# A change to a kernel

A Trainium2 kernel in raw Bass. Each change is traced through the code before it is run; then its result is given, and at the end why.

## The inputs

From the reference program:

~~~python
kernel_name = 'mk_early_fusion_embed_d1_tok_img256_r4_a2ace6'
~~~

The reference program's inputs, by name, type and shape:

~~~text
x: float32 [8, 64, 64, 64]
x_txt: int32 [8, 128]
L0_tok_Wq: float32 [64, 64]
L0_tok_bq: float32 [64]
L0_tok_Wk: float32 [64, 64]
L0_tok_bk: float32 [64]
L0_tok_Wv: float32 [64, 64]
L0_tok_bv: float32 [64]
L0_tok_Wo: float32 [64, 64]
L0_tok_bo: float32 [64]
L0_txt_shared_embedding: float32 [12504, 64]
L0_txt_hash_weights_table: float32 [25000, 2]
L0_attn_Wf: float32 [64, 512]
L0_attn_Uf: float32 [128, 512]
L0_attn_bf: float32 [512]
L0_attn_Wb: float32 [64, 512]
L0_attn_Ub: float32 [128, 512]
L0_attn_bb: float32 [512]
L0_attn_Wd: float32 [256, 512]
L0_attn_Ud: float32 [128, 512]
L0_attn_bd: float32 [512]
L0_attn_Wo: float32 [128, 64]
L0_attn_bo: float32 [64]
L0_ffn_attention_mask: float32 [8, 1, 1, 1024]
L0_ffn_wr: float32 [64, 1]
L0_ffn_br: float32 [1]
L0_ffn_w1: float32 [64, 256]
L0_ffn_b1: float32 [256]
L0_ffn_w2: float32 [256, 64]
L0_ffn_b2: float32 [64]
~~~

## The kernel

This version passes the check below. Parts that the changes do not touch are left out, as marked.

~~~python
from contextlib import ExitStack
import concourse.bass as bass
from concourse import mybir
F32 = mybir.dt.float32
F16 = mybir.dt.float16
BF16 = mybir.dt.bfloat16
I32 = mybir.dt.int32
ALU = mybir.AluOpType
ACT = mybir.ActivationFunctionType
AX = mybir.AxisListType
B, D, W = 8, 64, 64
GS, NH = 8, 8
T_IMG, T_TXT = (W // GS) ** 2, 128
T = T_IMG + T_TXT
HID = 128
PAIRS = B // 2
STRIPS = W // GS
SC = GS * B
TOK = T * B
CH_T = 16
CC = CH_T * B
CHUNKS = T // CH_T
TXT_CHUNKS = T_TXT // CH_T
IMG_CHUNKS = T_IMG // CH_T
HALF = T // 2
KEEP = max(1, int(0.5 * T)) - 1
EPS = 1e-5
HASH_P, HASH_M, HASH_IC = 100003, 12500, 4
HASH_A = (12345, 20011)
HASH_B = (6789, 54321)
VOCAB = 25000
# ... lines 32 to 37 stand in the diff
NEG = -30000.0
ROOT_MAGIC = float(0x5f3759df)
GELU_C, GELU_S = 0.044715, 0.7978845608028654
PA = {}
_at = 0
# ... lines 43 to 49 stand in the diff
PA_FIRST = PA["Uf"][0]
# ... lines 51 to 57 stand in the diff
def build(nc, x, ids, table, hashw, packa, packb, out):
    with ExitStack() as ctx:
        def sb(name, shape, dt=F32):
            return ctx.enter_context(nc.sbuf_tensor(name, shape, dt))
        def psum(name):
            return ctx.enter_context(nc.psum_tensor(name, [128, 512], F32))
        def sem(name):
            return ctx.enter_context(nc.semaphore(name))
        ca = sb("ca", [128, PA_N])
        cb = sb("cb", [65, PB_N])
        def A(name, rows=128):
            return ca[0:rows, PA[name][0]:PA[name][1]]
        def Bc(name, rows=D):
            return cb[0:rows, PB[name][0]:PB[name][1]]
# ... lines 72 to 98 left out
        hidx = sb("hidx", [128, 2 * B], I32)
        widx = sb("widx", [128, B], I32)
        emb = sb("emb", [128, 2, B, D])
# ... lines 102 to 127 stand in the diff
        sq = sb("sq", [D, CC])
        cen = sb("cen", [D, CC])
        var, var_nh, rstd, rt, ru, three_half = [sb(n, [128, 1]) for n in ("var", "var_nh", "rstd", "rt", "ru", "three_half")]
# ... lines 131 to 147 left out
        zA, zB, p_small, p_a, p_b, p_x0, p_x1, p_t = [psum(n) for n in (
            "zA", "zB", "p_small", "p_a", "p_b", "p_x0", "p_x1", "p_t")]
        p_x = [p_x0, p_x1]
# ... lines 151 to 183 stand in the diff
            return wcol[:, 8 * j:8 * j + 8].rearrange("p (o b) -> p o b", o=1).broadcast_to([HALF, n, B])
        def tb(ap):
# ... lines 186 to 196 left out
        def _(sp):
# ... lines 198 to 211 left out
            store(sp, 0)
            store(sp, 2)
# ... lines 214 to 229 stand in the diff
                done[0] += 1
                ins.then_inc(S["hash"], 1)
                pool.wait_ge(S["hash"], done[0])
# ... lines 233 to 259 left out
            pool.tensor_copy(hidx[:, :], hp[:, :]).then_inc(S["hidx"], 1)
            pool.tensor_scalar(widx[:, :], idf[:, :], float(VOCAB - 1), None, ALU.min).then_inc(S["hidx"], 1)
# ... lines 262 to 272 left out
            wd = [0]
            def w_(ins):
                wd[0] += 1
                ins.then_inc(S["weights"], 1)
            def settle():
                pool.wait_ge(S["weights"], wd[0])
            def g_block(ap, n):
                return ap.rearrange("p (n c) -> p n c", n=n)[:, :, 0:128]
            pool.wait_ge(s_cl, 16)
            pool.wait_ge(s_cb, 16)
# ... lines 283 to 291 stand in the diff
            w_(pool.tensor_scalar(A("Wo"), A("Wo"), 1.0 / H_SCALE, None, ALU.mult))
# ... lines 293 to 312 stand in the diff
            pool.wait_ge(S["txt"], 2)
            pool.tensor_tensor(txt[:, :, :], emb[:, 0, :, :], emb[:, 1, :, :], ALU.add).then_inc(S["txt"], 1)
            def each(ap):
                return ap[:, :].rearrange("p (b o) -> p b o", o=1).broadcast_to([128, B, D])
            pool.wait_ge(S["tsum"], 1)
            pool.tensor_scalar(tmean[:, :], tmean[:, :], 1.0 / D, None, ALU.mult).then_inc(S["tmean"], 1)
            pool.wait_ge(S["tmean"], 1)
            pool.tensor_tensor(txtn[:, :, :], txt[:, :, :], each(tmean), ALU.subtract).then_inc(S["tcen"], 1)
            pool.wait_ge(S["tcen"], 1)
            pool.tensor_tensor(txt_sq[:, :, :], txtn[:, :, :], txtn[:, :, :], ALU.mult).then_inc(S["tsq"], 1)
            pool.wait_ge(S["tseed"], 1)
            for r in range(3):
                for m, (o, a, b, op) in enumerate(((tr1, troot, troot, ALU.mult), (tr2, tr1, tv_nh, ALU.mult),
# ... lines 326 to 332 stand in the diff
            def newton(k):
                pool.wait_ge(S["vseed"], k + 1)
# ... lines 335 to 343 left out
            pool.tensor_tensor(tb(tie[1]), tb(equal[1]), earlier(0, HALF), ALU.mult).then_inc(S["pool_beats"], 1)
        @block.tensor
# ... lines 346 to 358 stand in the diff
                if not first:
                    pe.wait_ge(xt_copied[e], (3 - 2 * e) * m)
# ... lines 361 to 364 left out
            def query(m):
                pe.wait_ge(S["qsum"], m + 1)
                mm(p_small[:, 0:32], A("wq"), qsum[:, bass.ds(m * 32, 32)]).then_inc(S["qp_mm"], 1)
# ... lines 368 to 398 left out
            def context(n):
                pe.wait_ge(S["y"], n + 1)
# ... lines 401 to 406 stand in the diff
                last.then_inc(S["o_mm"], 1)
            def strips(n, u, first):
# ... lines 409 to 433 left out
            pe.wait_ge(S["h1"], STRIPS - 2)
            context(STRIPS - 2)
            pe.wait_ge(xt_copied[0], 3 * STRIPS)
            pe.wait_ge(xt_copied[1], STRIPS)
            pe.wait_ge(S["txt"], 3)
            for b in range(B):
                last = pe.transpose(p_x[b // 4][0:D, (b % 4) * 128:(b % 4) * 128 + 128], txt[:, b, :], A("ident"))
# ... lines 441 to 449 stand in the diff
                    last = mm(p_t[:, k * CC:k * CC + CC], rcol[:, k:k + 1].broadcast_to([128, 128]), A("ident"))
                last.then_inc(S["bc_mm"], 1)
            probs_out(STRIPS - 1)
            pe.wait_ge(s_cb, 16)
            pe.wait_ge(S["h1"], 2 * EARLY)
            centre(0, EARLY)
            attn_out(STRIPS - 2)
            pixel_sums(STRIPS - 1, 1, None)
            pe.wait_ge(S["sq"], 1)
            variances(0, EARLY)
# ... lines 460 to 551 stand in the diff
            def mlp(u, k):
                if u == 1:
                    mm(p_t[0:D, 0:CC], A("Wo"), hist[:, :]).then_inc(S["f_mm"], 1)
                elif u == 2:
                    pe.wait_ge(S["h2"], k + 1)
                    mm(p_small[:, 0:CC], Bc("center"), h2[:, :]).then_inc(S["fcen"], 1)
                elif u == 3:
                    pe.wait_ge(S["fsq"], k + 1)
                    mm(p_a[:, 0:1], sq[:, :], Bc("mean")[:, 0:1]).then_inc(S["fvar"], 1)
# ... lines 561 to 567 left out
                elif u == 9:
                    mm(p_a[:, 256:256 + CC], Bc("wr", 65), xn[:, :]).then_inc(S["r_mm"], 1)
# ... lines 570 to 572 left out
                elif u == 12:
                    mm(p_x1[:, 0:CC], A("w2b"), ug[:, 128:256], start=False).then_inc(S["y2_mm"], 1)
                elif u == 13:
                    pe.wait_ge(S["bt"], k + 1)
                    pe.wait_ge(S["at"], k + 1)
# ... lines 578 to 589 stand in the diff
                for b in range(B):
                    last = pe.transpose(p_t[0:HALF, 256 + 8 * hf + b:256 + 8 * hf + b + 1], rivals[:, hf, :, b],
                                        A("ident", 1)[:, 0:1])
                last.then_inc(S["wc_mm"], 1)
            dec_body(0, False)
# ... lines 595 to 601 stand in the diff
                    rival_weights(1)
            pe.wait_ge(S["ab"], CHUNKS)
# ... lines 604 to 611 left out
        def _(act):
# ... lines 613 to 634 left out
            def sums(n):
                act.wait_ge(S["y_mm"], n + 1)
                act.wait_ge(S["rsum"], n + 1)
                for j in range(4):
                    last = act.activation(yrow[:, j * 128:j * 128 + 128], zA[:, j * 128:j * 128 + 128], ACT.Copy,
                                          scale=rsum[:, j:j + 1])
# ... lines 641 to 669 left out
            def squares(q, c0, c1):
                act.wait_ge(S["cen"], q)
# ... lines 672 to 678 stand in the diff
            act.copy(tcols[:, 4:8, :], p_x1[0:D, :].rearrange("d (b t) -> d b t", b=4)).then_inc(S["tt_copy"], 1)
# ... lines 680 to 724 stand in the diff
                    act.activation(sq[:, :], p_small[0:D, 0:CC], ACT.Square).then_inc(S["fsq"], 1)
                    act.copy(cen[:, :], p_small[0:D, 0:CC]).then_inc(S["cenc"], 1)
                elif u == 7:
                    act.wait_ge(S["u_mm"], 2 * k + 2)
                    act.activation(usq[:, :], p_b[:, 0:256], ACT.Square).then_inc(S["usq"], 1)
                elif u == 8:
                    act.wait_ge(S["r_mm"], k + 1)
                    act.copy(wrow[:, bass.ds(k * CC, CC)], p_a[:, 256:256 + CC]).then_inc(S["wrow"], 1)
                elif u == 9:
                    act.wait_ge(S["uin2"], k + 1)
                    act.activation(uth[:, :], uin2[:, :], ACT.Tanh, scale=GELU_S).then_inc(S["uth"], 1)
                elif u == 12:
                    act.wait_ge(S["ab_mm"], k + 1)
# ... lines 738 to 744 stand in the diff
            with act.Fori(1, CHUNKS) as k:
                dec_body(k, True)
            for u in range(CH_T):
                mlp(u, CHUNKS - 1)
            store(act, 1)
# ... lines 750 to 758 stand in the diff
                for p in range(PAIRS):
                    last = v.tensor_reduce(qsum[:, bass.ds(m * 32 + p * GS, GS)],
# ... lines 761 to 792 left out
            def tokens(n, o=zB):
                v.wait_ge(S["o_mm"], n + 1)
                v.tensor_scalar(h1T[:, bass.ds(n * SC, SC)].rearrange("d (g p e) -> d e p g", p=PAIRS, e=2),
                                o[0:D, 0:64].rearrange("d (e p g) -> d e p g", e=2, p=PAIRS),
                                Bc("bo"), None, ALU.add).then_inc(S["h1"], 1)
# ... lines 798 to 812 left out
            v.tensor_scalar(A("wq"), A("wq"), 1.0 / (GS * GS), None, ALU.mult).then_inc(S["wq"], 1)
# ... lines 814 to 827 left out
                v.tensor_reduce(tvar[:, :], txt_sq[:, :, :], AX.X, ALU.add).then_inc(S["tvar"], 1)
                v.wait_ge(S["tvar"], 1)
                v.tensor_scalar(tvar[:, :], tvar[:, :], 1.0 / D, EPS, ALU.mult, ALU.add).then_inc(S["tvar"], 1)
# ... lines 831 to 837 left out
            v.wait_ge(S["txt"], 3)
            v.tensor_reduce(tmean[:, :], txt[:, :, :], AX.X, ALU.add).then_inc(S["tsum"], 1)
            strips(STRIPS - 2, 0, 0, True, text_variances)
            v.wait_ge(S["tt_mm"], 1)
            v.tensor_copy(tcols[:, 0:4, :], p_x0[0:D, :].rearrange("d (b t) -> d b t", b=4)).then_inc(S["tt_copy"], 1)
            rd = [0]
            def r_(ins):
                rd[0] += 1
# ... lines 846 to 856 stand in the diff
                r_(v.tensor_scalar(rcol[:, c].bitcast(I32), rtmp[:, c].bitcast(I32), -1.0, ROOT_MAGIC, ALU.mult, ALU.add))
                root()
            def root_better(c0, c1):
# ... lines 860 to 864 left out
                r_(v.scalar_tensor_tensor(rcol[:, c], rtmp[:, c], 1.5, rcol[:, c], ALU.add, ALU.mult))
                root()
# ... lines 867 to 919 stand in the diff
            enc_body(CHUNKS - 1, False)
            v.wait_ge(S["lat"], 1)
            v.scalar_tensor_tensor(zc[:, :].rearrange("p (g b) -> p g b", g=4), p_t[:, 0:32].rearrange("p (g b) -> p g b", g=4),
# ... lines 923 to 931 stand in the diff
            v.tensor_tensor(zcs[1][:, :], zc[:, :], zcs[0][:, :], ALU.subtract).then_inc(S["zcs"], 1)
            def mlp(u, k):
                if u == 0:
                    v.wait_ge(S["f_mm"], k + 1)
                    v.scalar_tensor_tensor(h2[:, :], p_t[0:D, 0:CC], Bc("boA"), h1T[:, bass.ds(k * CC, CC)], ALU.add,
                                           ALU.add).then_inc(S["h2"], 1)
# ... lines 938 to 953 left out
                    v.tensor_tensor(parts[0:D, :], h2[:, :], xn[0:D, :], ALU.add).then_inc(S["at"], 1)
# ... lines 955 to 957 left out
                elif u == 8:
                    v.wait_ge(S["uin"], k + 1)
                    v.tensor_tensor(uin2[:, :], uin[:, :], p_b[:, 0:256], ALU.mult).then_inc(S["uin2"], 1)
                elif u == 9:
                    v.wait_ge(S["uth"], k + 1)
                    v.scalar_tensor_tensor(ug[:, :], uth[:, :], 1.0, p_b[:, 0:256], ALU.add, ALU.mult).then_inc(S["ug"], 1)
                elif u == 11:
                    v.wait_ge(S["y2_mm"], k + 1)
                    v.wait_ge(S["wrow"], k + 1)
                    v.scalar_tensor_tensor(parts[D:128, :], p_x1[D:128, 0:CC], A("b2")[D:128, :],
# ... lines 968 to 978 stand in the diff
                v.wait_ge(S["wc_mm"], hf + 1)
                v.tensor_copy(wcol[:, 8 * hf:8 * hf + 8], p_t[0:HALF, 256 + 8 * hf:256 + 8 * hf + 8]).then_inc(S["wcol"], 1)
# ... lines 981 to 1021 left out
def kernel(**inputs):
# ... lines 1023 to 1026 left out
    inp = {k: np.asarray(v) for k, v in inputs.items()}
    pa, pb = np.zeros((128, PA_N), f), np.zeros((65, PB_N), f)
    def put(name, val):
        val = np.asarray(val, f)
        pa[:val.shape[0], PA[name][0]:PA[name][1]] = val
    def putb(name, val):
        val = np.asarray(val, f)
        pb[:val.shape[0], PB[name][0]:PB[name][1]] = val
# ... lines 1035 to 1039 left out
    def gates(m):
        m = m.reshape(m.shape[0], 4, HID)
        return np.concatenate([m[:, k] for k in (2, 1, 0, 3)], axis=1)
# ... lines 1043 to 1063 left out
    wd = gates(inp["L0_attn_Wd"])
# ... lines 1065 to 1071 left out
    putb("center", np.tile(np.eye(D) - 1.0 / D, 2))
    putb("mean", np.full((D, 128), 1.0 / D))
# ... lines 1074 to 1081 stand in the diff
        "x": np.ascontiguousarray(inp["x"]),
        "ids": np.ascontiguousarray(inp["x_txt"].T),
# ... lines 1084 to 1094 left out
~~~

## The check

Each version is built for the chip and then run in the instruction-level simulator with its race detector on. The run must end, and the outputs must be finite and agree with the reference within bounds. A version can fail by a data race, a semaphore race, a deadlock, NaN or inf, wrong values, a read of memory that it has not written, or a refusal by the build. The simulator fills memory that was never written with NaN and refuses most reads of bytes that still belong to an earlier tile.

## Change 1, to the kernel above

~~~diff
--- before.py
+++ after.py
@@ -32,6 +32,8 @@
 DIGIT = 128
 H_SCALE = 2.0 ** 15
 U_SCALE = 2.0 ** 4
+X_SCALE = 2.0 ** 12
+W_SCALE = H_SCALE * U_SCALE / X_SCALE
 SEED_SCALE = 2.0 ** 5
 SEED_IDENT = H_SCALE * U_SCALE / SEED_SCALE
 Z_ACT = 0.5 / (H_SCALE * U_SCALE)
@@ -43,7 +45,8 @@
 for _name, _n in (("ident", 128), ("wq", 128), ("wk", 128), ("wv", 128), ("wo0", D), ("wo1", D), ("res0", D), ("res1", D),
                   ("headmask", 16), ("groupmask", 512), ("bq", 1), ("bv", 1),
                   ("Uf", 512), ("Ub", 512), ("Ud", 512), ("Wd0", 512), ("Wd1", 512), ("bd", 4),
-                  ("Wo", D), ("w2a", 128), ("w2b", 128), ("b2", 1), ("before", HALF)):
+                  ("Wo", D), ("w2a", 128), ("w2b", 128), ("b2", 1), ("before", HALF),
+                  ("Wx2", 1024), ("Wxb", 1024)):
     PA[_name] = (_at, _at + _n)
     _at += _n
 PA_N = _at
@@ -51,7 +54,7 @@
 PB = {}
 _at = 0
 for _name, _n in (("center", 128), ("mean", 128), ("bo", 1), ("boA", 1),
-                  ("Wf", 512), ("Wb", 512), ("w1", 256), ("wr", 128)):
+                  ("w1", 256), ("wr", 128)):
     PB[_name] = (_at, _at + _n)
     _at += _n
 PB_N = _at
@@ -102,26 +105,30 @@
         hwt = sb("hwt", [128, B, 2])
         txt = sb("txt", [128, B, D])
         sqT = sb("sqT", [D, T_IMG * B])
-        spread = sb("spread", [D, T_IMG * B])
+        spread = sb("spread", [128, T_IMG * B])
+        xs = sb("xs", [128, T_IMG * B])
         vcol, vhalf, rcol, rtmp = [sb(n, [128, IMG_CHUNKS]) for n in ("vcol", "vhalf", "rcol", "rtmp")]
         txtn = sb("txtn", [128, B, D])
+        txt2 = sb("txt2", [128, B, 2, D])
         txt_sq = sb("txt_sq", [128, B, D])
         tmean, tvar, tv_nh, troot, tr1, tr2, t_three = [sb(n, [128, B]) for n in (
             "tmean", "tvar", "tv_nh", "troot", "tr1", "tr2", "t_three")]
-        xnT = sb("xnT", [65, TOK])
-        seeds = [sb(f"seeds{p}", [128, 2 * CH_T * 32], F16) for p in range(2)]
+        XK = sb("XK", [128, TOK], F16)
+        XC = sb("XC", [128, TOK], F16)
+        WK = sb("WK", [128, 2 * 512], F16)
+        WC = sb("WC", [128, 2 * 512], F16)
         ident16 = sb("ident16", [128, 128], F16)
         Ua = sb("Ua", [128, 3 * 512], F16)
         Ul = sb("Ul", [128, 3 * 512], F16)
         Wda = sb("Wda", [128, 2 * 512], F16)
         Wdl = sb("Wdl", [128, 2 * 512], F16)
-        G = sb("G", [128, 2, 5, 16])
-        prod = sb("prod", [128, 2, 16])
-        osc = sb("osc", [128, 16])
-        tc = sb("tc", [128, 16])
-        H = sb("H", [128, 16])
-        ha = sb("ha", [128, 16], F16)
-        hb = sb("hb", [128, 16], F16)
+        G = [sb(f"G{d}", [128, 2, 5, B]) for d in range(2)]
+        prod = [sb(f"prod{d}", [128, 2, B]) for d in range(2)]
+        osc = [sb(f"osc{d}", [128, B]) for d in range(2)]
+        tc = [sb(f"tc{d}", [128, B]) for d in range(2)]
+        H = [sb(f"H{d}", [128, B]) for d in range(2)]
+        ha = [sb(f"ha{d}", [128, B], F16) for d in range(2)]
+        hb = [sb(f"hb{d}", [128, B], F16) for d in range(2)]
         zc = sb("zc", [128, 32])
         zcs = [sb(f"zcs{p}", [128, 32], F16) for p in range(2)]
         hist = sb("hist", [128, CC])
@@ -151,33 +158,29 @@
         s_ca, s_cl, s_cb, s_ids = sem("s_ca"), sem("s_cl"), sem("s_cb"), sem("s_ids")
         s_x = [sem("s_x0"), sem("s_x1")]
         xt_copied = [sem("xt_copied0"), sem("xt_copied1")]
-        proj = [sem("proj_f"), sem("proj_b")]
+        L = {n: [sem(f"s_{n}{d}") for d in range(2)] for n in (
+            "zgfi zo gates ogate prod cell osc tanhc ha hfull hb".split())}
         S = {n: sem("s_" + n) for n in (
             "xr qsum qp_mm qp qm qk_mm qk score_mm score negmax exp rsum xt_mm pt_mm pt y_mm yrow yt_mm y c_mm cmask ctxv ctxb "
-            "o_mm h1 wq cen sq var root bc_mm xnT seed_a seed_b hash hidx gath txt tt_mm tt_copy weights memset "
-            "tsum tmean tcen tsq tvar tseed tnewton txtn tn_mm tn_copy spread zgfi zgfi_back zo gates ogate prod cell osc tanhc ha hfull hb first_h wd lat zc zcs "
+            "o_mm h1 wq cen sq var root bc_mm xs xk_img x_img xk_txt xc_txt x_txt hash hidx gath txt tt_mm tt_copy weights memset "
+            "tsum tmean tcen tsq tvar tseed tnewton txtn tn_mm spread first_h wd lat zc zcs "
             "f_mm h2 fcen fsq cenc fvar varp vseed newton fbc xn "
             "r_mm wrow u_mm usq uin uin2 uth ug y2_mm bt at ab_mm ab wc_mm wcol equal beats pool_beats rank keep fin out"
         ).split()}
         block = ctx.enter_context(nc.Block())
         x_dram = x.rearrange("(p two) c (g w) h -> g (two c) p (w h)", two=2, w=GS)
-        WEIGHTS = 18
+        WEIGHTS = 23
         ROOTS = 13
         EARLY = IMG_CHUNKS - 1
         xt_bank, XT_ORDER = (p_x0, p_x1, p_a, zA), (2, 0, 1, 3)
-        tncols = xnT[0:D, T_IMG * B:TOK].rearrange("d (t b) -> d b t", b=B)
+        def xcols(tile, rows, j):
+            return tile[rows, T_IMG * B:TOK].rearrange("d (t b) -> d b t", b=B)[:, 4 * j:4 * j + 4, :]
+        def tn_bank(rows, j):
+            return p_x[j][rows, :].rearrange("d (b t) -> d b t", b=4)
+        UP, DOWN = slice(0, D), slice(D, 128)
         tcols = h1T[:, T_IMG * B:TOK].rearrange("d (t b) -> d b t", b=B)
         z_bank = (zA, p_a)
-        def seed_at(d, u):
-            return (d * CH_T + (u if d == 0 else CH_T - 1 - u)) * 32
-        def half_tokens(h, d):
-            return (h if d == 0 else 1 - h) * CH_T // 2
-        def seed_half(part, h, d):
-            at_ = (d * CH_T + half_tokens(h, d)) * 32
-            return seeds[part][:, at_:at_ + CH_T // 2 * 32].rearrange("p (t g b) -> p g t b", g=4, b=B)
-        def proj_half(h, d):
-            t0 = half_tokens(h, d)
-            return p_x[d][:, :].rearrange("p (g t b) -> p g t b", g=4, b=B)[:, :, t0:t0 + CH_T // 2, :]
+        o_bank = (zB, p_small)
         def own(i):
             return wrow[0:HALF, i * HALF * B:(i + 1) * HALF * B].rearrange("p (t b) -> p t b", b=B)
         def rival(j, n):
@@ -214,16 +217,17 @@
             sp.wait_ge(S["out"], 16 * CHUNKS // STORE_CHUNKS)
         @block.gpsimd
         def _(pool):
-            pool.memset(G[:, :, 0:4, :], 0.0).then_inc(S["gates"], 1)
-            pool.memset(G[:, :, 4, :], 0.0).then_inc(S["ogate"], 1)
-            pool.memset(ha[:, :], 0.0).then_inc(S["ha"], 1)
-            pool.memset(hb[:, :], 0.0).then_inc(S["hb"], 1)
+            for d in range(2):
+                pool.memset(G[d][:, :, 0:4, :], 0.0).then_inc(L["gates"][d], 1)
+                pool.memset(G[d][:, :, 4, :], 0.0).then_inc(L["ogate"][d], 1)
+                pool.memset(ha[d][:, :], 0.0).then_inc(L["ha"][d], 1)
+                pool.memset(hb[d][:, :], 0.0).then_inc(L["hb"][d], 1)
             pool.memset(three_half[:, :], 1.5).then_inc(S["memset"], 1)
             pool.memset(t_three[:, :], 1.5).then_inc(S["memset"], 1)
             pool.memset(ones16[:, :], 1.0).then_inc(S["memset"], 1)
             pool.wait_ge(S["memset"], 3)
             pool.memset(xn[64:65, :], 1.0).then_inc(S["memset"], 1)
-            pool.memset(xnT[64:65, :], 1.0).then_inc(S["memset"], 1)
+            pool.memset(XC[DOWN, :], X_SCALE).then_inc(S["memset"], 1)
             pool.wait_ge(S["memset"], 5)
             done = [0]
             def h_(ins):
@@ -283,9 +287,10 @@
             pool.wait_ge(s_ca, 16)
             Uall = ca[:, PA["Uf"][0]:PA["Ud"][1]]
             Wdall = ca[:, PA["Wd0"][0]:PA["Wd1"][1]]
-            Win = cb[:, PB["Wf"][0]:PB["Wb"][1]]
+            Wx2, Wxb = A("Wx2"), A("Wxb")
             w2all = ca[:, PA["w2a"][0]:PA["w2b"][1]]
-            w_(pool.tensor_scalar(Win, Win, SEED_SCALE, None, ALU.mult))
+            w_(pool.tensor_scalar(Wx2, Wx2, W_SCALE, None, ALU.mult))
+            w_(pool.tensor_scalar(Wxb, Wxb, W_SCALE, None, ALU.mult))
             w_(pool.tensor_scalar(Uall, Uall, U_SCALE, None, ALU.mult))
             w_(pool.tensor_scalar(Wdall, Wdall, U_SCALE, None, ALU.mult))
             w_(pool.tensor_scalar(A("bd"), A("bd"), SEED_SCALE, None, ALU.mult))
@@ -293,20 +298,27 @@
             w_(pool.tensor_scalar(w2all, w2all, 0.5, None, ALU.mult))
             w_(pool.tensor_scalar(ident16[:, :], A("ident"), SEED_IDENT, None, ALU.mult))
             settle()
-            w_(pool.tensor_scalar(g_block(Win, 2), g_block(Win, 2), 2.0, None, ALU.mult))
+            w_(pool.tensor_scalar(g_block(Wx2, 2), g_block(Wx2, 2), 2.0, None, ALU.mult))
+            w_(pool.tensor_scalar(g_block(Wxb, 2), g_block(Wxb, 2), 2.0, None, ALU.mult))
             w_(pool.tensor_scalar(g_block(Uall, 3), g_block(Uall, 3), 2.0, None, ALU.mult))
             w_(pool.tensor_scalar(g_block(Wdall, 2), g_block(Wdall, 2), 2.0, None, ALU.mult))
             w_(pool.tensor_scalar(A("bd")[:, 0:1], A("bd")[:, 0:1], 2.0, None, ALU.mult))
             settle()
+            w_(pool.tensor_copy(WK[:, :], Wx2))
+            w_(pool.tensor_copy(WC[:, :], Wxb))
             for m in range(3):
                 w_(pool.tensor_copy(Ua[:, m * 512:m * 512 + 512], Uall[:, m * 512:m * 512 + 512]))
             settle()
             for m in range(3):
                 c = slice(m * 512, m * 512 + 512)
                 w_(pool.tensor_tensor(Ul[:, c], Uall[:, c], Ua[:, c], ALU.subtract))
-            w_(pool.tensor_copy(zcs[0][:, 0:2], A("bd")[:, 0:2]))
+            pool.wait_ge(S["gath"], 24 * 16)
+            settle()
+            w_(pool.tensor_tensor(WC[UP, :], Wxb[UP, :], WC[UP, :], ALU.subtract))
+            settle()
+            w_(pool.tensor_tensor(WC[96:128, :], Wxb[96:128, :], WC[96:128, :], ALU.subtract))
+            settle()
             assert wd[0] == WEIGHTS
-            pool.wait_ge(S["gath"], 24 * 16)
             for k in range(2):
                 pool.tensor_tensor(emb[:, k, :, :], emb[:, k, :, :],
                                    hwt[:, :, k:k + 1].broadcast_to([128, B, D]), ALU.mult).then_inc(S["txt"], 1)
@@ -326,7 +338,8 @@
                                                    (tr1, tr2, t_three, ALU.add), (troot, tr1, troot, ALU.mult))):
                     pool.tensor_tensor(o[:, :], a[:, :], b[:, :], op).then_inc(S["tnewton"], 1)
                     pool.wait_ge(S["tnewton"], 4 * r + m + 1)
-            pool.tensor_tensor(txtn[:, :, :], txtn[:, :, :], each(troot), ALU.mult).then_inc(S["txtn"], 1)
+            for i in range(2):
+                pool.tensor_tensor(txt2[:, :, i, :], txtn[:, :, :], each(troot), ALU.mult).then_inc(S["txtn"], 1)
             pool.tensor_copy(Wda[:, :], Wdall).then_inc(S["wd"], 1)
             pool.wait_ge(S["wd"], 1)
             pool.tensor_tensor(Wdl[:, :], Wdall, Wda[:, :], ALU.subtract).then_inc(S["wd"], 1)
@@ -346,13 +359,6 @@
         def _(pe):
             def mm(o, l, r, start=True, stop=True):
                 return pe.matmul(o, l, r, start=start, stop=stop, skip_group_check=True)
-            def project(c, d, gates, ahead=False):
-                cols = c * CC if d == 0 else (CHUNKS - 1) * CC - c * CC
-                for g in gates:
-                    last = mm(p_x[d][:, g * CC:g * CC + CC], Bc("Wf" if d == 0 else "Wb", 65)[:, g * 128:g * 128 + 128],
-                              xnT[:, bass.ds(cols, CC)])
-                if gates[-1] == 3:
-                    last.then_inc(proj[d], 1)
             def pixels_out(m, s, e, first=False):
                 if e == 0:
                     pe.wait_ge(S["xr"], m + 1)
@@ -401,6 +407,8 @@
                 mm(zB[:, :], A("wv"), ysb[:, :]).then_inc(S["c_mm"], 1)
             def attn_out(n, o=zB):
                 pe.wait_ge(S["ctxb"], n + 1)
+                if o is p_t:
+                    pe.wait_ge(S["spread"], 1)
                 for e in range(2):
                     mm(o[0:D, 32 * e:32 * e + 32], A(f"wo{e}"), ctxb[:, :], start=(e == 0), stop=False)
                     last = mm(o[0:D, 32 * e:32 * e + 32], A(f"res{e}"), qsum[:, bass.ds(n * 32, 32)], start=False)
@@ -441,9 +449,9 @@
             last.then_inc(S["tt_mm"], 1)
             def centre(c0, c1):
                 mm(p_b[:, c0 * CC:c1 * CC], Bc("center"), h1T[:, c0 * CC:c1 * CC]).then_inc(S["cen"], 1)
-            def variances(c0, c1):
+            def variances(c0, c1, o=p_small):
                 for k in range(c0, c1):
-                    last = mm(p_small[:, k:k + 1], sqT[:, k * CC:k * CC + CC], Bc("mean")[:, 0:1])
+                    last = mm(o[:, k:k + 1], sqT[:, k * CC:k * CC + CC], Bc("mean")[:, 0:1])
                 last.then_inc(S["var"], 1)
             def spread_roots(c0, c1):
                 for k in range(c0, c1):
@@ -460,92 +468,90 @@
             sums_out(STRIPS - 1)
             pe.wait_ge(S["h1"], STRIPS - 1)
             context(STRIPS - 1)
-            pe.wait_ge(S["txtn"], 1)
+            pe.wait_ge(S["txtn"], 2)
             pe.wait_ge(S["tt_copy"], 2)
             for b in range(B):
-                last = pe.transpose(p_x[b // 4][0:D, (b % 4) * 128:(b % 4) * 128 + 128], txtn[:, b, :], A("ident"))
+                last = pe.transpose(p_x[b // 4][:, (b % 4) * 128:(b % 4) * 128 + 128],
+                                    txt2[:, b, :, :].rearrange("p i d -> p (i d)"), A("ident"))
             last.then_inc(S["tn_mm"], 1)
             pe.wait_ge(S["root"], ROOTS)
             spread_roots(0, EARLY)
-            pe.wait_ge(S["weights"], WEIGHTS)
-            pe.wait_ge(S["memset"], 5)
-            pe.wait_ge(S["tn_copy"], 2)
-            project(0, 1, range(4))
-            pe.wait_ge(S["xnT"], 1)
-            project(0, 0, range(4))
             def last_chunk(u):
                 if u == 1:
-                    attn_out(STRIPS - 1, p_small)
+                    attn_out(STRIPS - 1, p_t)
                 elif u == 3:
                     pe.wait_ge(S["h1"], STRIPS)
                     centre(EARLY, IMG_CHUNKS)
                 elif u == 5:
                     pe.wait_ge(S["sq"], 2)
-                    variances(EARLY, IMG_CHUNKS)
+                    variances(EARLY, IMG_CHUNKS, p_t)
                 elif u == 13:
                     pe.wait_ge(S["root"], 2 * ROOTS)
                     spread_roots(EARLY, IMG_CHUNKS)
             def U(part, net, g):
                 return part[:, net * 512 + g * 128:net * 512 + g * 128 + 128]
-            def z_gfi(d):
-                return z_bank[d][:, 0:3 * B].rearrange("p (g b) -> p g b", g=3)
-            def z_o(d):
-                return zB[:, 8 * d:8 * d + 8]
-            def seed(rows, dirs, t):
-                pe.wait_ge(S["gates"], t + 1)
+            def z(g, d):
+                return o_bank[d][:, 0:B] if g == 3 else z_bank[d][:, g * B:g * B + B]
+            def seed(rows, t):
+                pe.wait_ge(L["gates"][0], t + 1)
                 for part in range(2):
-                    for d in range(dirs):
-                        mm(z_gfi(d), ident16[:, :], rows(part, d)[:, 0:24], start=(part == 0))
-                pe.wait_ge(S["ogate"], t + 1)
+                    mm(zA[:, 0:24], ident16[:, :], rows(part)[:, 0:24], start=(part == 0))
+                pe.wait_ge(L["ogate"][0], t + 1)
                 for part in range(2):
-                    for d in range(dirs):
-                        mm(z_o(d), ident16[:, :], rows(part, d)[:, 24:32], start=(part == 0 and d == 0))
-            def recur(nets, t):
-                z = lambda g, d: z_o(d) if g == 3 else z_gfi(d)[:, g, :]
-                def high(gs):
-                    for d, net in enumerate(nets):
-                        for g in gs:
-                            for part in (Ua, Ul):
-                                mm(z(g, d), U(part, net, g), ha[:, 8 * d:8 * d + 8], start=False)
-                def low(gs, d):
-                    for g in gs:
-                        last = mm(z(g, d), U(Ua, nets[d], g), hb[:, 8 * d:8 * d + 8], start=False)
-                    return last
-                pe.wait_ge(S["ha"], t + 1)
-                high(range(3))
-                if len(nets) == 1:
-                    high([3])
-                pe.wait_ge(S["hb"], t + 1)
-                low(range(3), 0).then_inc(S["zgfi"], 1)
-                if len(nets) == 2:
-                    low(range(3), 1).then_inc(S["zgfi_back"], 1)
-                    high([3])
-                    low([3], 0)
-                low([3], len(nets) - 1).then_inc(S["zo"], 1)
+                    mm(zB[:, 0:B], ident16[:, :], rows(part)[:, 24:32], start=(part == 0))
+            def inputs(d, t):
+                token = t if d == 0 else -t + (T - 1)
+                cols = bass.ds(token * B, B)
+                pe.wait_ge(L["gates"][d], t + 1)
+                for g in range(4):
+                    if g == 3:
+                        pe.wait_ge(L["ogate"][d], t + 1)
+                    w = slice(d * 512 + g * 128, d * 512 + g * 128 + 128)
+                    mm(z(g, d), WK[:, w], XK[:, cols], start=(g in (0, 3)))
+                    mm(z(g, d), WC[:, w], XC[:, cols], start=False)
+            def recur(d, net, t):
+                def high(g):
+                    for part in (Ua, Ul):
+                        mm(z(g, d), U(part, net, g), ha[d][:, :], start=False)
+                def low(g):
+                    return mm(z(g, d), U(Ua, net, g), hb[d][:, :], start=False)
+                pe.wait_ge(L["ha"][d], t + 1)
+                for g in range(4):
+                    high(g)
+                pe.wait_ge(L["hb"][d], t + 1)
+                for g in range(3):
+                    last = low(g)
+                last.then_inc(L["zgfi"][d], 1)
+                low(3).then_inc(L["zo"][d], 1)
             def enc_body(c, ahead, extra=None):
                 for u in range(CH_T):
-                    if u % 8 == 0:
-                        pe.wait_ge(S["seed_b"], 4 * c + (2 + u // 4))
-                    seed(lambda part, d: seeds[part][:, seed_at(d, u):seed_at(d, u) + 32], 2, c * CH_T + u)
-                    if ahead and 4 <= u < 12:
-                        if u == 4:
-                            pe.wait_ge(S["seed_b"], 4 * c + 3)
-                        project(c + 1, (u - 4) // 4, [u % 4])
+                    t = c * CH_T + u
+                    recur(0, 0, t)
+                    inputs(1, t)
                     if extra is not None:
                         extra(u)
-                    recur((0, 1), c * CH_T + u)
+                    recur(1, 1, t)
+                    if ahead or u < CH_T - 1:
+                        inputs(0, c * CH_T + (u + 1))
+            pe.wait_ge(S["weights"], WEIGHTS)
+            pe.wait_ge(S["memset"], 5)
+            pe.wait_ge(S["x_img"], 1)
+            inputs(0, 0)
+            pe.wait_ge(S["x_txt"], 2)
             enc_body(0, True, last_chunk)
-            pe.wait_ge(S["xnT"], 2)
+            pe.wait_ge(S["x_img"], 2)
             with pe.Fori(1, CHUNKS - 1) as c:
                 enc_body(c, True)
             enc_body(CHUNKS - 1, False)
-            pe.wait_ge(S["hb"], T + 1)
+            for d in range(2):
+                pe.wait_ge(L["ha"][d], T + 1)
+                pe.wait_ge(L["hb"][d], T + 1)
             pe.wait_ge(S["wd"], 2)
             for g in range(4):
                 for d in range(2):
-                    c, b = slice(d * 512 + g * 128, d * 512 + g * 128 + 128), slice(8 * d, 8 * d + 8)
+                    c = slice(d * 512 + g * 128, d * 512 + g * 128 + 128)
                     for part, state in ((Wda, ha), (Wdl, ha), (Wda, hb)):
-                        last = mm(p_t[:, 8 * g:8 * g + 8], part[:, c], state[:, b],
+                        last = mm(p_t[:, 8 * g:8 * g + 8], part[:, c], state[d][:, :],
                                   start=(g == 0 and d == 0 and part is Wda and state is ha))
             last.then_inc(S["lat"], 1)
             pe.wait_ge(S["zcs"], 2)
@@ -578,12 +584,12 @@
                     pe.transpose(p_x0[:, 0:CC], parts[:, :], A("ident")).then_inc(S["ab_mm"], 1)
             def dec_body(k, behind, extra={}):
                 for u in range(CH_T):
-                    seed(lambda part, d: zcs[part][:, :], 1, k * CH_T + (T + u))
+                    seed(lambda part: zcs[part][:, :], k * CH_T + (T + u))
                     if behind:
                         mlp(u, k - 1)
                     if u in extra:
                         extra[u]()
-                    recur((2,), k * CH_T + (T + u))
+                    recur(0, 2, k * CH_T + (T + u))
             rivals = wrow[0:1, :].rearrange("p (h t b) -> p h t b", h=2, b=B)
             def rival_weights(hf):
                 pe.wait_ge(S["wrow"], CHUNKS // 2 * (hf + 1))
@@ -595,7 +601,7 @@
             with pe.Fori(1, CHUNKS - 1) as k:
                 dec_body(k, True)
             dec_body(CHUNKS - 1, True, {4: lambda: rival_weights(0)})
-            pe.wait_ge(S["hb"], 2 * T + 1)
+            pe.wait_ge(L["hb"][0], 2 * T + 1)
             for u in range(CH_T):
                 mlp(u, CHUNKS - 1)
                 if u == 10:
@@ -672,7 +678,10 @@
                 act.activation(sqT[:, c0 * CC:c1 * CC], p_b[0:D, c0 * CC:c1 * CC], ACT.Square).then_inc(S["sq"], 1)
             def roots(q, c0, c1):
                 act.wait_ge(S["bc_mm"], q)
-                act.copy(spread[:, c0 * CC:c1 * CC], p_t[0:D, c0 * CC:c1 * CC]).then_inc(S["spread"], 1)
+                act.copy(spread[:, c0 * CC:c1 * CC], p_t[:, c0 * CC:c1 * CC]).then_inc(S["spread"], 1)
+            def image_high(q, c0, c1):
+                act.wait_ge(S["xs"], q)
+                act.copy(XK[:, c0 * CC:c1 * CC], xs[:, c0 * CC:c1 * CC]).then_inc(S["xk_img"], 1)
             probs(STRIPS - 1)
             squares(1, 0, EARLY)
             act.wait_ge(S["tt_mm"], 1)
@@ -680,45 +689,35 @@
             sums(STRIPS - 1)
             sums_by_token(STRIPS - 1)
             act.wait_ge(S["tn_mm"], 1)
-            act.copy(tncols[:, 4:8, :], p_x1[0:D, :].rearrange("d (b t) -> d b t", b=4)).then_inc(S["tn_copy"], 1)
+            act.activation(xcols(XK, slice(0, 128), 1), tn_bank(slice(0, 128), 1), ACT.Copy, scale=X_SCALE).then_inc(S["xk_txt"], 1)
             roots(1, 0, EARLY)
+            act.wait_ge(S["xc_txt"], 1)
+            act.activation(xcols(XK, slice(0, 128), 0), tn_bank(slice(0, 128), 0), ACT.Copy, scale=X_SCALE).then_inc(S["xk_txt"], 1)
+            image_high(1, 0, EARLY)
             def last_chunk(u):
                 if u == 3:
                     squares(2, EARLY, IMG_CHUNKS)
                 elif u == 13:
                     roots(2, EARLY, IMG_CHUNKS)
-            def seeds_high(c, h, d):
-                act.wait_ge(proj[d], c + 1)
-                act.copy(seed_half(0, h, d), proj_half(h, d)).then_inc(S["seed_a"], 1)
-            def step(t, par, nb):
-                def gates(d):
-                    return act.activation(G[:, par, 1:4, B * d:B * d + B],
-                                          z_bank[d][:, 0:3 * B].rearrange("p (g b) -> p g b", g=3), ACT.Tanh, scale=Z_ACT)
-                act.wait_ge(S["zgfi"], t + 1)
-                last = gates(0)
-                if nb == 2 * B:
-                    act.wait_ge(S["zgfi_back"], t + 1)
-                    last = gates(1)
-                last.then_inc(S["gates"], 1)
-                act.wait_ge(S["zo"], t + 1)
-                act.activation(G[:, par, 4, 0:nb], zB[:, 0:nb], ACT.Tanh, scale=Z_ACT).then_inc(S["ogate"], 1)
-                act.wait_ge(S["cell"], t + 1)
-                act.activation(tc[:, 0:nb], G[:, 1 - par, 0, 0:nb], ACT.Tanh, scale=0.5).then_inc(S["tanhc"], 1)
-            def enc_body(c, ahead, extra=None):
+                elif u == 14:
+                    image_high(2, EARLY, IMG_CHUNKS)
+            def step(d, t, par):
+                act.wait_ge(L["zgfi"][d], t + 1)
+                act.activation(G[d][:, par, 1:4, :], z_bank[d][:, 0:3 * B].rearrange("p (g b) -> p g b", g=3), ACT.Tanh,
+                               scale=Z_ACT).then_inc(L["gates"][d], 1)
+                act.wait_ge(L["zo"][d], t + 1)
+                act.activation(G[d][:, par, 4, :], o_bank[d][:, 0:B], ACT.Tanh, scale=Z_ACT).then_inc(L["ogate"][d], 1)
+                act.wait_ge(L["cell"][d], t + 1)
+                act.activation(tc[d][:, :], G[d][:, 1 - par, 0, :], ACT.Tanh, scale=0.5).then_inc(L["tanhc"][d], 1)
+            def enc_body(c, extra=None):
                 for u in range(CH_T):
-                    step(c * CH_T + u, u % 2, 2 * B)
+                    for d in range(2):
+                        step(d, c * CH_T + u, u % 2)
                     if extra is not None:
                         extra(u)
-                    if u in (0, 2):
-                        seeds_high(c, 1, u // 2)
-                    elif ahead and u in (9, 12):
-                        seeds_high(c + 1, 0, (u - 9) // 3)
-            for d in range(2):
-                seeds_high(0, 0, d)
-            enc_body(0, True, last_chunk)
-            with act.Fori(1, CHUNKS - 1) as c:
-                enc_body(c, True)
-            enc_body(CHUNKS - 1, False)
+            enc_body(0, last_chunk)
+            with act.Fori(1, CHUNKS) as c:
+                enc_body(c)
             def mlp(u, k):
                 if u == 1:
                     act.wait_ge(S["fcen"], k + 1)
@@ -738,7 +737,7 @@
                     act.copy(ab[:, bass.ds(k * 128, 128)], p_x0[:, 0:CC]).then_inc(S["ab"], 1)
             def dec_body(k, behind):
                 for u in range(CH_T):
-                    step(k * CH_T + (T + u), u % 2, B)
+                    step(0, k * CH_T + (T + u), u % 2)
                     if behind:
                         mlp(u, k - 1)
             dec_body(0, False)
@@ -750,9 +749,6 @@
             store(act, 3)
         @block.vector
         def _(v):
-            def seeds_low(c, h, d):
-                v.wait_ge(S["seed_a"], 4 * c + (2 * h + d + 1))
-                v.tensor_tensor(seed_half(1, h, d), proj_half(h, d), seed_half(0, h, d), ALU.subtract).then_inc(S["seed_b"], 1)
             hm_b = A("headmask").rearrange("p (o m) -> p o m", o=1).broadcast_to([128, 32, 16])
             def group_sums(m, s, loads):
                 v.wait_ge(s_x[s], 16 * loads)
@@ -846,11 +842,11 @@
                 ins.then_inc(S["root"], 1)
             def root():
                 v.wait_ge(S["root"], rd[0])
-            def root_guess(q, c0, c1):
+            def root_guess(q, c0, c1, o=p_small):
                 c = slice(c0, c1)
                 v.wait_ge(S["var"], q)
-                r_(v.tensor_scalar(vcol[:, c], p_small[:, c], EPS, None, ALU.add))
-                r_(v.tensor_scalar(vhalf[:, c], p_small[:, c], EPS, -0.5, ALU.add, ALU.mult))
+                r_(v.tensor_scalar(vcol[:, c], o[:, c], EPS, None, ALU.add))
+                r_(v.tensor_scalar(vhalf[:, c], o[:, c], EPS, -0.5, ALU.add, ALU.mult))
                 root()
                 r_(v.tensor_scalar(rtmp[:, c].bitcast(I32), vcol[:, c].bitcast(I32), 1, None, ALU.logical_shift_right))
                 root()
@@ -867,53 +863,85 @@
             def normalised(q, c0, c1):
                 c = slice(c0 * CC, c1 * CC)
                 v.wait_ge(S["spread"], q)
-                v.tensor_tensor(xnT[0:D, c], p_b[0:D, c], spread[:, c], ALU.mult).then_inc(S["xnT"], 1)
+                v.scalar_tensor_tensor(xs[:, c], p_b[:, c], X_SCALE, spread[:, c], ALU.mult, ALU.mult).then_inc(S["xs"], 1)
+            def image_low(q, c0, c1):
+                c = slice(c0 * CC, c1 * CC)
+                v.wait_ge(S["xs"], q)
+                v.tensor_copy(XC[UP, c], xs[UP, c])
+                v.wait_ge(S["xk_img"], q)
+                v.tensor_tensor(XK[DOWN, c], xs[DOWN, c], XK[DOWN, c], ALU.subtract).then_inc(S["x_img"], 1)
+            def text_copy(j):
+                if j == 1:
+                    v.wait_ge(S["xk_txt"], 1)
+                return v.tensor_scalar(xcols(XC, UP, j), tn_bank(UP, j), X_SCALE, None, ALU.mult)
+            def text_low(j):
+                v.wait_ge(S["xk_txt"], 2 - j)
+                v.scalar_tensor_tensor(xcols(XK, DOWN, j), tn_bank(DOWN, j), X_SCALE, xcols(XK, DOWN, j), ALU.mult,
+                                       ALU.subtract).then_inc(S["x_txt"], 1)
             root_guess(1, 0, EARLY)
             for _ in range(3):
                 root_better(0, EARLY)
             assert rd[0] == ROOTS
             context_own(STRIPS - 1)
             v.wait_ge(S["tn_mm"], 1)
-            v.tensor_copy(tncols[:, 0:4, :], p_x0[0:D, :].rearrange("d (b t) -> d b t", b=4)).then_inc(S["tn_copy"], 1)
+            text_copy(0).then_inc(S["xc_txt"], 1)
             normalised(1, 0, EARLY)
+            text_copy(1)
+            text_low(1)
+            image_low(1, 0, EARLY)
+            text_low(0)
             context(STRIPS - 1)
             def last_chunk(u):
                 if u == 1:
-                    tokens(STRIPS - 1, p_small)
+                    tokens(STRIPS - 1, p_t)
                 elif u == 5:
-                    root_guess(2, EARLY, IMG_CHUNKS)
+                    root_guess(2, EARLY, IMG_CHUNKS, p_t)
                 elif u in (6, 7, 8):
                     root_better(EARLY, IMG_CHUNKS)
                 elif u == 14:
                     normalised(2, EARLY, IMG_CHUNKS)
-            def step(t, par, nb, h_out):
-                v.wait_ge(S["gates"], t + 2)
-                v.scalar_tensor_tensor(prod[:, :, 0:nb], G[:, par, 2:4, 0:nb], 1.0, G[:, par, 0:2, 0:nb], ALU.add,
-                                       ALU.mult).then_inc(S["prod"], 1)
-                v.wait_ge(S["prod"], t + 1)
-                v.scalar_tensor_tensor(G[:, 1 - par, 0, 0:nb], prod[:, 0, 0:nb], 0.5, prod[:, 1, 0:nb], ALU.mult,
-                                       ALU.add).then_inc(S["cell"], 1)
-                v.wait_ge(S["ogate"], t + 2)
-                v.tensor_scalar(osc[:, 0:nb], G[:, par, 4, 0:nb], 1.0, 0.5 * H_SCALE, ALU.add,
-                                ALU.mult).then_inc(S["osc"], 1)
-                v.wait_ge(S["tanhc"], t + 1)
-                v.wait_ge(S["osc"], t + 1)
-                v.tensor_tensor(ha[:, 0:nb], osc[:, 0:nb], tc[:, 0:nb], ALU.mult).then_inc(S["ha"], 1)
-                v.tensor_tensor(h_out, osc[:, 0:nb], tc[:, 0:nb], ALU.mult).then_inc(S["hfull"], 1)
-                v.wait_ge(S["hfull"], t + 1)
-                v.tensor_tensor(hb[:, 0:nb], h_out, ha[:, 0:nb], ALU.subtract).then_inc(S["hb"], 1)
+                elif u == 15:
+                    image_low(2, EARLY, IMG_CHUNKS)
+            def products(d, t, par):
+                v.wait_ge(L["gates"][d], t + 2)
+                v.scalar_tensor_tensor(prod[d][:, :, :], G[d][:, par, 2:4, :], 1.0, G[d][:, par, 0:2, :], ALU.add,
+                                       ALU.mult).then_inc(L["prod"][d], 1)
+            def cell(d, t, par):
+                v.wait_ge(L["prod"][d], t + 1)
+                v.scalar_tensor_tensor(G[d][:, 1 - par, 0, :], prod[d][:, 0, :], 0.5, prod[d][:, 1, :], ALU.mult,
+                                       ALU.add).then_inc(L["cell"][d], 1)
+            def scaled_o(d, t, par):
+                v.wait_ge(L["ogate"][d], t + 2)
+                v.tensor_scalar(osc[d][:, :], G[d][:, par, 4, :], 1.0, 0.5 * H_SCALE, ALU.add,
+                                ALU.mult).then_inc(L["osc"][d], 1)
+            def state_high(d, t, h_out):
+                v.wait_ge(L["tanhc"][d], t + 1)
+                v.wait_ge(L["osc"][d], t + 1)
+                v.tensor_tensor(ha[d][:, :], osc[d][:, :], tc[d][:, :], ALU.mult).then_inc(L["ha"][d], 1)
+                v.tensor_tensor(h_out, osc[d][:, :], tc[d][:, :], ALU.mult).then_inc(L["hfull"][d], 1)
+            def state_low(d, t, h_out):
+                v.wait_ge(L["hfull"][d], t + 1)
+                v.tensor_tensor(hb[d][:, :], h_out, ha[d][:, :], ALU.subtract).then_inc(L["hb"][d], 1)
             def enc_body(c, ahead, extra=None):
                 for u in range(CH_T):
-                    step(c * CH_T + u, u % 2, 2 * B, H[:, :])
+                    t, par = c * CH_T + u, u % 2
+                    state_high(0, t, H[0][:, :])
+                    products(1, t, par)
+                    state_low(0, t, H[0][:, :])
+                    cell(1, t, par)
+                    scaled_o(1, t, par)
                     if extra is not None:
                         extra(u)
-                    if u in (1, 3):
-                        seeds_low(c, 1, u // 2)
-                    elif ahead and u in (10, 13):
-                        seeds_low(c + 1, 0, (u - 10) // 3)
-            v.wait_ge(S["memset"], 5)
-            for d in range(2):
-                seeds_low(0, 0, d)
+                    state_high(1, t, H[1][:, :])
+                    if ahead or u < CH_T - 1:
+                        products(0, c * CH_T + (u + 1), 1 - par)
+                    state_low(1, t, H[1][:, :])
+                    if ahead or u < CH_T - 1:
+                        cell(0, c * CH_T + (u + 1), 1 - par)
+                        scaled_o(0, c * CH_T + (u + 1), 1 - par)
+            products(0, 0, 0)
+            cell(0, 0, 0)
+            scaled_o(0, 0, 0)
             enc_body(0, True, last_chunk)
             with v.Fori(1, CHUNKS - 1) as c:
                 enc_body(c, True)
@@ -923,9 +951,9 @@
                                    SEED_SCALE / (H_SCALE * U_SCALE),
                                    A("bd").rearrange("p (g o) -> p g o", o=1).broadcast_to([128, 4, B]), ALU.mult,
                                    ALU.add).then_inc(S["zc"], 1)
-            v.memset(G[:, 0, 0, :], 0.0).then_inc(S["zc"], 1)
-            v.memset(ha[:, :], 0.0).then_inc(S["zc"], 1)
-            v.memset(hb[:, :], 0.0).then_inc(S["zc"], 1)
+            v.memset(G[0][:, 0, 0, :], 0.0).then_inc(S["zc"], 1)
+            v.memset(ha[0][:, :], 0.0).then_inc(S["zc"], 1)
+            v.memset(hb[0][:, :], 0.0).then_inc(S["zc"], 1)
             v.wait_ge(S["zc"], 4)
             v.tensor_copy(zcs[0][:, :], zc[:, :]).then_inc(S["zcs"], 1)
             v.wait_ge(S["zcs"], 1)
@@ -968,11 +996,16 @@
                                            wrow[D:128, bass.ds(k * CC, CC)], ALU.add, ALU.mult).then_inc(S["bt"], 1)
             def dec_body(k, behind, extra=None):
                 for u in range(CH_T):
-                    step(k * CH_T + (T + u), u % 2, B, H[:, 0:B] if u == 0 else hist[:, u * B:u * B + B])
+                    t, h_out = k * CH_T + (T + u), H[0][:, :] if u == 0 else hist[:, u * B:u * B + B]
+                    products(0, t, u % 2)
+                    cell(0, t, u % 2)
+                    scaled_o(0, t, u % 2)
+                    state_high(0, t, h_out)
+                    state_low(0, t, h_out)
                     if behind:
                         mlp(u, k - 1)
                     if u == 1:
-                        v.tensor_copy(hist[:, 0:B], H[:, 0:B]).then_inc(S["first_h"], 1)
+                        v.tensor_copy(hist[:, 0:B], H[0][:, :]).then_inc(S["first_h"], 1)
                     if extra is not None:
                         extra(u)
             def rival_columns(hf):
@@ -1074,8 +1107,11 @@
     putb("bo", inp["L0_tok_bo"][:, None])
     putb("boA", inp["L0_attn_bo"][:, None])
     put("b2", twice(inp["L0_ffn_b2"]))
-    for n, b in (("Wf", "bf"), ("Wb", "bb")):
-        putb(n, gates(np.concatenate([inp["L0_attn_" + n], inp["L0_attn_" + b][None]])))
+    wx = np.concatenate([gates(inp["L0_attn_" + n]) for n in ("Wf", "Wb")], axis=1)
+    bx = np.concatenate([gates(inp["L0_attn_" + n][None]) for n in ("bf", "bb")], axis=1)
+    none = np.zeros((31, 2 * 512), f)
+    put("Wx2", np.concatenate([wx, wx]))
+    put("Wxb", np.concatenate([wx, bx, none, bx, none]))
     putb("w1", np.concatenate([inp["L0_ffn_w1"], inp["L0_ffn_b1"][None]]))
     putb("wr", np.repeat(np.concatenate([inp["L0_ffn_wr"], inp["L0_ffn_br"][None]]), 128, axis=1))
     arrays = {
~~~

### Trace

1. Hunks, in order.
- Constants: X_SCALE = 2^12, W_SCALE = 2^19/2^12 = 2^7.
- PA gains Wx2 and Wxb (1024 columns each). PB loses Wf and Wb.
- Buffers: spread grows to 128 rows; xs, txt2, XK, XC, WK, WC are added; xnT and seeds go. G, prod, osc, tc, H, ha, hb become one tile per direction.
- Semaphores: pairs in L; new xs, xk_img, x_img, xk_txt, xc_txt, x_txt. WEIGHTS = 23. o_bank = (zB, p_small).
- Pool: memsets per direction, XC[DOWN] = 4096, weight splitting, the gath wait moved, txt2 written twice.
- PE: project removed; inputs and recur per direction; the last strip's attn_out and variances go to p_t.
- ACT and DVE: image/text high and low parts, steps per direction.
- Host: Wx2 and Wxb packed. Decoder uses direction 0.

2. Is WEIGHTS right? First group: Wx2, Wxb, Uall, Wdall, bd, Wo, w2all, ident16 = 8. Doubling adds 5 (13), WK and WC make 15, Ua three make 18, Ul three make 21, then WC[UP] 22 and WC[96:128] 23. The assert holds, and PE waits for 23.

3. Is the split arithmetic correct? Wxb rows are 64 of wx, row 64 bx, 31 zeros, row 96 bx, 31 zeros: 128 rows. Wx2 is 128 rows. WK·XK gives wh·xh + wh·xl. WC holds wl in rows 0..63, bias high in row 64, bias low in row 96, and XC holds xh above and 4096 below. The sum is wl·xh + bias. Scale is 2^12·2^7 = 2^19, which equals H_SCALE·U_SCALE, as Z_ACT wants. A normalised value of 64 features is below 8, so 8·4096 = 32768 fits fp16. Only wl·xl is dropped, which is tiny.

4. In-place WC: both subtractions follow settle() after the copy, so the Pool read of its own output is waited for. Starts 0, 64 and 96 are quadrant starts. Wx2 and Wxb lie after PA_FIRST, and Pool waits s_cl before using them.

5. SBUF growth: ca +8192, cb −4096, xs +2048, txt2 +4096, xnT −6144, seeds −4096, XK and XC +6144, WK and WC +4096: about +10 KiB. The total cannot be formed, since allocations are left out.

6. Text path. PE waits txtn 2 and tt_copy 2, then transposes [128,128] blocks into p_x0 and p_x1. ACT reads p_x1 (xk_txt 1) while DVE reads p_x0 (xc_txt 1). DVE's text_copy(1) waits xk_txt 1, ACT's p_x0 read waits xc_txt 1, and text_low(0) waits xk_txt 2. ACT and DVE never share a bank. text_low(1) runs beside ACT's p_x0 read, on p_x1: different banks.

7. Image path. normalised(1) reads all rows of p_b; "center" has 128 columns and the root broadcast fills 128 rows of p_t, so all are written. image_low waits xs 1, copies XC, then waits xk_img 1 and increments x_img. The XC copy has no increment; it stands before the x_img instruction on the strict-FIFO DVE, and its consumer PE waits for that later one. Cycle? ACT: xk_txt 1, roots, wait xc_txt, xk_txt 2, image_high waits xs 1. DVE: xc_txt, wait spread 1, xs, text_low(1), wait xk_img. Each wait is met by an earlier item on the other queue.

8. XC bytes: Pool writes DOWN (memset 5), DVE writes UP; PE waits memset 5, x_img 1 before inputs(0,0), and x_txt 2 before the rest. DVE's removed memset wait guarded no new access; its first gates wait comes through PE, which waited 5.

9. First trip, direction 0. inputs(0,0) waits gates 1 and ogate 1 from the memsets. g=0 starts zA and clears the bank's bits; g=1 and 2 overwrite, then add. g=3 starts zB. recur waits ha 1, hb 1, increments zgfi 1, zo 1. ACT raises gates to 2, DVE products waits t+2 = 2. Every memset increment is consumed before an ACT or DVE increment, so no threshold is ambiguous.

10. Direction 1: inputs(1,0) takes token 191 and writes p_a and p_small. Older variance reads of p_small are ended by root 13, which PE waited for. Next trip: inputs(0,1) waits gates 2 before zA and ogate 2 before zB, so ACT's reads are over.

11. Could inputs(0,0) overwrite zB while the last strip's context is still read? PE waits x_img 1; on DVE context_own(STRIPS−1) stands before it, but context(STRIPS−1) stands after text_low(0). If context itself reads zB there is a race. The bodies are left out. The semaphore names c_mm, cmask, ctxv, ctxb, and the [128,32,16] head mask suggest that context_own reads the bank and context only reduces the masked copy. This stays an exposure.

12. State hazards. state_high(0,t) waits tanhc t+1 and osc t+1; osc follows ogate t+2 and hence zo t+1, after PE's last ha and hb read. tc is rewritten only after cell t+1, which DVE issues behind state_high(t−1). G of the same parity is rewritten by ACT after ha t+1. products(0,t+1) reads the cell value through gates t+3, which follows ACT's cell wait in step t. Clean.

13. Chunk 0 extras. u=1: PE waits ctxb, spread 1, writes p_t; DVE tokens reads it. u=3: PE waits h1 8, centre; ACT squares. u=5: PE waits sq 2, writes p_t[:,3:4]; the reader uses column 3 of p_t. u=13: root 26, bc_mm 2, ACT roots. u=14: DVE xs 2, ACT image_high after both its steps. u=15: x_img 2. No PE extra at u waits on a DVE or ACT extra at the same u or later, and the waits between the ACT and DVE extras (spread 2, xs 2, xk_img 2) are each met by an item that the other queue reaches first, so no cycle. Early columns reach token 47; chunk 0 uses up to token 16, and PE waits x_img 2 before the loop.

14. Middle trip c=6, u=15: t=111, token 80 backward, inputs(0,112). Last: t=191, token 0; ahead False skips inputs and products on both sides; ACT does 16 steps per chunk. Final ha and hb are 193 = T+1. PE waits both directions before p_t and the MLP banks; that chain also covers ACT's reads of p_a and p_small.

15. Decoder: zc reaches 4 with the three memsets, zcs 2 orders them with PE. seed waits gates 193, recur ha 193, final hb[0] is 385 = 2T+1.

16. Builder legality: `-t + (T - 1)` needs negation of a loop expression, and 32 dynamic column offsets per body need registers. The Trainium skill does not say; neither can be refuted from the lines. DVE's XK[DOWN] and xs[DOWN] inputs share a quadrant, and all PSUM outputs are fp32 from matmuls.

17. Weighing: no certain fault is found. The riskiest new access is inputs(0,0) into zB, closed by `pe.wait_ge(S["x_img"], 1)` if context_own is the only bank reader. The remaining risks are that race and the register expressions. The forecast is a pass.

Verdict before the run: it passes the check (chance of passing: 76 in 100).

### Result

The version passed the check. It also gave the right result on a Trainium2 chip.

## Why change 1 passed

A near version failed with a data race:

~~~text
RaceCondition: Serialization hazard (Pool instruction with Q7 core 6 reading SBUF partitions 96-111 then Pool instruction with Q7 core 0 reading SBUF partitions 96-111): the earlier instruction completes at semaphore $169 >= 384 and engine Pool has only waited for $169 >= 0 when the current instruction issues; two Q7 cores both reading, or both writing, the same 16 SBUF partitions at the same time can corrupt data and hang the Pool engine (seen on trn2 hardware). Make the Pool engine wait for the earlier instruction's completion before it issues the current one.
Earlier instruction:
[cut]
~~~

From that version to this one:

~~~diff
--- before.py
+++ after.py
@@ -310,11 +310,14 @@
                 w_(pool.tensor_copy(Ua[:, m * 512:m * 512 + 512], Uall[:, m * 512:m * 512 + 512]))
             settle()
-            w_(pool.tensor_tensor(WC[UP, :], Wxb[UP, :], WC[UP, :], ALU.subtract))
-            w_(pool.tensor_tensor(WC[96:128, :], Wxb[96:128, :], WC[96:128, :], ALU.subtract))
             for m in range(3):
                 c = slice(m * 512, m * 512 + 512)
                 w_(pool.tensor_tensor(Ul[:, c], Uall[:, c], Ua[:, c], ALU.subtract))
+            pool.wait_ge(S["gath"], 24 * 16)
+            settle()
+            w_(pool.tensor_tensor(WC[UP, :], Wxb[UP, :], WC[UP, :], ALU.subtract))
+            settle()
+            w_(pool.tensor_tensor(WC[96:128, :], Wxb[96:128, :], WC[96:128, :], ALU.subtract))
+            settle()
             assert wd[0] == WEIGHTS
-            pool.wait_ge(S["gath"], 24 * 16)
             for k in range(2):
                 pool.tensor_tensor(emb[:, k, :, :], emb[:, k, :, :],
~~~

The easiest place to break is the Pool subtraction on `WC[96:128, :]`. Its operand starts at partition 96, so, with Q7 cores counted from the operand's start, core 0 serves partitions 96-111. In a 128-partition instruction core 6 serves them. Two Pool instructions that overlap but start at different partitions can thus put two cores on the same 16 partitions, and program order on Pool does not hold the cores apart.

The message gives the rule: Pool must wait for the earlier instruction's completion. In the near version the earlier one completes at semaphore $169 >= 384, and 24 * 16 = 384, so it is very likely a gather counted by `S["gath"]`. There, `pool.wait_ge(S["gath"], 24 * 16)` stood after the `WC[96:128, :]` subtraction. Here it stands before both WC subtractions.

The `settle()` calls separate two other pairs in which two cores share partitions: the full-width `Ul` subtractions and `WC[96:128, :]`, and the latter and the full-width `emb` multiplies. `WC[UP, :]` starts at partition 0 like the full-width instructions, and it shares no partition with `WC[96:128, :]`. The near version had WC[96:128] directly before the full-width `Ul` subtractions with no wait; its message names only the first pair, so that further hazard is not run.

The trace in hindsight. The forecast was right, but the trace did not reach the risk that the near version shows. Step 4 came nearest. It looked at read-after-write and quadrant starts, not at Q7 cores sharing partitions, and never used the moved gath wait.

Step 11 states no fault, only a doubt about zB at inputs(0,0) that rested on left-out bodies. PE waits `pe.wait_ge(S["x_txt"], 2)` only afterwards, so that wait does not cover it; the pass with the race detector on settles it for the checker.

Step 13's numbers hold: with u = 15 and ahead true, inputs(0, 16) is the last of direction 0 in chunk 0, and EARLY = 3 gives 3 * 16 - 1 = 47. Step 16's doubt about register expressions is settled by the build.

To carry over. When a Pool instruction with a nonzero start partition is added or moved, check that Pool waits for the completion of every earlier Pool instruction, gathers included, in which a different Q7 core reads the same 16 partitions that this one reads, or writes the same 16 that it writes, and that later ones with another start partition, full-width ones included, wait for it likewise.
